# Graph network layers with segment-softmax edge aggregation into node tiles

A Trainium2 kernel in raw Bass, and a series of changes to it. Each change is traced through the code, then its result is given.

`Plan` builds one in-order queue per engine and turns tokens into semaphore waits. `edges` walks 49 blocks of 2048 edges against 49 node tiles, 97 steps merged as `i = t + b` with a closing merge for `steps`. In each step the vector engine writes `dl` and sixteen one-hot slices of `S`, the tensor engine multiplies them with message rows into `PA`, the scalar engine copies `PA` to `PS`, and the vector engine adds the sums of the step before into `net.acc`. For H of 8 or 1, `merge_1` computes differences of maxima in `sm`, `merge_exp` turns them into factors in `ac`, and `merge_2` applies these. The counters `sa` (vector, starts at 1), `sp` (tensor, starts at `KB`) and `sc` (scalar) order the engines.

## The inputs

The reference program's inputs, by name, type and shape:

~~~text
x: float32 [6250, 128]
src: int32 [100000]
dst: int32 [100000]
edge_attr_32: float32 [100000, 32]
edge_attr_4: float32 [100000, 4]
edge_weight: float32 [100000]
edge_weight_n2: float32 [100000]
L0_gnn_ln_gamma: float32 [128]
L0_gnn_ln_beta: float32 [128]
L0_gnn_W_in: float32 [128, 128]
L0_gnn_b_in: float32 [128]
L0_gnn_W_u: float32 [128, 8]
L0_gnn_b_u: float32 [8]
L0_gnn_W_v: float32 [128, 8]
L0_gnn_W_ff: float32 [128, 128]
L0_gnn_b_ff: float32 [128]
L1_gnn_W: float32 [128, 128]
L1_gnn_b: float32 [128]
L1_gnn_gamma: float32 [128]
L1_gnn_beta: float32 [128]
L2_gnn_W1: float32 [128, 128]
L2_gnn_as1: float32 [128]
L2_gnn_ad1: float32 [128]
L2_gnn_b1: float32 [128]
L2_gnn_W2: float32 [128, 128]
L2_gnn_as2: float32 [128]
L2_gnn_ad2: float32 [128]
L2_gnn_b2: float32 [128]
L3_gnn_rad_W1: float32 [32, 128]
L3_gnn_rad_b1: float32 [128]
L3_gnn_rad_W2: float32 [128, 128]
L3_gnn_rad_b2: float32 [128]
L3_gnn_sph_W1: float32 [4, 128]
L3_gnn_sph_b1: float32 [128]
L3_gnn_sph_W2: float32 [128, 128]
L3_gnn_sph_b2: float32 [128]
L3_gnn_Wq: float32 [4, 32, 32]
L3_gnn_Wk: float32 [4, 32, 32]
L3_gnn_Wv: float32 [4, 32, 32]
~~~

## The kernel

This version passes the check below. Parts that the changes do not touch are left out, as marked.

~~~python
from contextlib import ExitStack
import numpy as np
import concourse.bass as bass
from concourse import mybir
F32 = mybir.dt.float32
BF16 = mybir.dt.bfloat16
I32 = mybir.dt.int32
ALU = mybir.AluOpType
ACT = mybir.ActivationFunctionType
AX = mybir.AxisListType
N = 6250
E = 100000
D = 128
NT = 49
NB = 49
KB = 16
EB = 2048
EP = NB * EB
NP = NT * 128
TAIL = N - (NT - 1) * 128
BIG = 1.0e30
NOWHERE = 1000000
GROUPS = [(4 * g, min(4, NT - 4 * g)) for g in range(13)]
class Plan:
    def __init__(self, nc, ctx, name):
        self.nc, self.ctx, self.name = nc, ctx, name
        self.queues = {k: [] for k in ("sync", "gpsimd", "scalar", "vector", "tensor")}
        self.sems, self.counts, self.seen = {}, {}, {}
    def sem(self, key):
        if key not in self.sems:
            self.sems[key] = self.ctx.enter_context(self.nc.semaphore(f"{self.name}_{key}"))
            self.counts[key] = 0
        return self.sems[key]
    def _waits(self, eng, after):
        out, last = [], {}
        flat = [t for a in after if a for t in (a if isinstance(a, list) else [a])]
        for key, value in flat:
            last[key] = max(value, last.get(key, 0))
        for key, value in last.items():
            if self.seen.get((eng, key), 0) < value:
                self.seen[(eng, key)] = value
                out.append((self.sem(key), value))
        return out
    def op(self, eng, fn, after=()):
        sem = self.sem(eng)
        waits = self._waits(eng, after)
        self.counts[eng] += 1
        def emit(e):
            for s, v in waits:
                e.wait_ge(s, v)
            fn(e).then_inc(sem, 1)
        self.queues[eng].append(emit)
        return (eng, self.counts[eng])
    def dma(self, eng, slot, fn, after=()):
        sem = self.sem(slot)
        waits = self._waits(eng, after)
        self.counts[slot] += 16
        def emit(e):
            for s, v in waits:
                e.wait_ge(s, v)
            fn(e).then_inc(sem, 16)
        self.queues[eng].append(emit)
        return (slot, self.counts[slot])
    def raw(self, eng, fn, after=()):
        waits = self._waits(eng, after)
        def emit(e):
            for s, v in waits:
                e.wait_ge(s, v)
            fn(e)
        self.queues[eng].append(emit)
    def finish(self):
        for key, value in self.counts.items():
            if key not in self.queues:
                self.raw("sync", lambda e: None, [(key, value)])
        with self.nc.Block() as block:
            for eng, queue in self.queues.items():
                def run(e, queue=queue):
                    for emit in queue:
                        emit(e)
                on = {"sync": block.sync, "gpsimd": block.gpsimd, "scalar": block.scalar,
                      "vector": block.vector, "tensor": block.tensor}
                on[eng](run)
def row_bcast(ap, parts):
    return bass.AP(ap.tensor, ap.offset, [[0, parts], [1, ap.shape[0]]])
class Net:
# ... lines 86 to 105 left out
    def dram(self, name, shape, dt=F32):
        return self.nc.dram_tensor(name, shape, dt, kind="Internal").ap()
    def sb(self, name, shape, dt=F32, ctx=None):
        return (ctx or self.ctx).enter_context(self.nc.sbuf_tensor(name, shape, dt))
    def ps(self, name, shape, ctx):
        return ctx.enter_context(self.nc.psum_tensor(name, shape, F32))
# ... lines 112 to 190 left out
        def flat(t):
            return t[:].rearrange("p b k -> p (b k)")
# ... lines 193 to 215 left out
def nodes(net, kind, dinv=None):
    nc, io = net.nc, net.io
    nm = f"n{kind}"
    H = {0: 8, 1: 0, 2: 1, 3: 1, 4: 0}[kind]
    W = {0: 136, 1: 128, 2: 129, 3: 129, 4: 128}[kind]
    tab = net.tabs[str(kind)]
    with ExitStack() as c2:
        p = Plan(nc, net.ctx, nm)
        def load(name, shape, ap):
            t = net.sb(nm + name, shape, ctx=c2)
            return t, p.dma("sync", "w_" + name, lambda e: e.dma_start(t[:], ap))
        def col(ap):
            return ap.rearrange("(p o) -> p o", o=1)
# ... lines 229 to 255 left out
        if kind == 3:
            hsrc, hready = net.aux[:].rearrange("p (t c) -> p t c", c=128), [None] * NT
        else:
            rs, nb, n0 = layernorm(net, p, net.x, c2, nm + "l", ())
            hready = [p.op("scalar", lambda e, t=t: e.activation(hn[:, t, :], net.x[:, t, :], ACT.Relu, bias=nb[:, t:t + 1], scale=rs[:, t:t + 1]), [n0]) for t in range(NT)]
            if kind == 0:
                rs2, nb2, n2 = layernorm(net, p, hn, c2, nm + "m", [[x] for x in hready])
                hready = [p.op("scalar", lambda e, t=t: e.activation(hn[:, t, :], hn[:, t, :], ACT.Identity, bias=nb2[:, t:t + 1], scale=rs2[:, t:t + 1]), [n2]) for t in range(NT)]
            hsrc = hn
        hT = net.sb(nm + "hT", [128, 2, 512], ctx=c2)
        gT = net.sb(nm + "gT", [128, 2, 512], ctx=c2)
        TB = net.sb(nm + "TB", [128, 2, 4, W], ctx=c2)
        P1 = [net.ps(f"{nm}P1{i}", [128, 4, 128], c2) for i in range(2)]
        P2 = net.ps(nm + "P2", [128, 512], c2) if H else None
        P3 = [net.ps(f"{nm}P3{i}", [128, 512], c2) for i in range(3)]
        P4 = net.ps(nm + "P4", [128, 4, 16], c2) if H else None
        w = 2 * H
        accv = None if kind == 4 else net.acc[:, 0:NT * {0: 146, 1: 128, 2: 130, 3: 130}[kind]].rearrange("p (t c) -> p t c", t=NT)
        stored = [None, None]
        free1, free3 = [None, None], [None, None, None]
        free2 = free4 = None
        hTfree, gTfree = [None, None], [None, None]
        n3 = 0
        sv = net.sv if H else None
        def group(g, t0, nt):
            nonlocal free2, free4, n3
# ... lines 282 to 284 left out
            L = nt * 128
            if kind == 0:
                ev = p.op("vector", lambda e: e.tensor_scalar(hT[:, s, 0:L], P1[s][:, 0:nt, :].rearrange("p a b -> p (a b)"), gam[:], bet[:], ALU.mult, ALU.add), [a, hTfree[s]] + ready)
            else:
                ev = p.op("vector", lambda e: e.tensor_copy(hT[:, s, 0:L], P1[s][:, 0:nt, :].rearrange("p a b -> p (a b)")), [a, hTfree[s]])
            free1[s] = ev
            if H:
                a = p.op("tensor", lambda e: e.matmul(P2[:, 0:L], Wm[:], hT[:, s, 0:L], start=True, stop=True), [ev, free2] + ready)
                if kind == 0:
                    e2 = p.op("scalar", lambda e: e.activation(gT[:, s, 0:L], P2[:, 0:L], ACT.Identity, bias=bcol[:]), [a, gTfree[s]] + ready)
                else:
                    e2 = p.op("scalar", lambda e: e.copy(gT[:, s, 0:L], P2[:, 0:L]), [a, gTfree[s]])
                free2 = e2
            fin = []
            if kind == 4:
                for j in range(nt):
                    b = n3 % 3
                    n3 += 1
                    a = p.op("tensor", lambda e, b=b, j=j: e.matmul(P3[b][:, 0:384], hT[:, s, 128 * j:128 * j + 128], Wm[:], start=True, stop=True), [ev, *(free3[b] or []), *ready])
                    eng = "scalar" if j % 2 else "vector"
                    def out(to, b, lo, hi, eng=eng):
                        return lambda e: (e.copy if eng == "scalar" else e.tensor_copy)(to, P3[b][:, lo:hi])
                    c = p.op(eng, out(TB[:, s, j, :], b, 0, 128), [a, stored[s]])
                    d = p.op(eng, out(net.kv[:, (t0 + j) * 256:(t0 + j + 1) * 256], b, 128, 384))
                    free3[b] = [c, d]
                    fin += [c, d]
                hTfree[s] = a
            else:
                b = n3 % 3
                n3 += 1
# ... lines 315 to 320 left out
                elif kind == 1:
                    for j in range(nt):
                        c = p.op("vector", lambda e, b=b, j=j: e.tensor_scalar(TB[:, s, j, 0:128], P3[b][:, 128 * j:128 * j + 128], net.dinv[:, t0 + j:t0 + j + 1], None, ALU.mult), [a, stored[s]])
                    fin.append(p.op("scalar", lambda e: e.copy(accv[:, t0:t0 + nt, 0:128], TB[:, s, 0:nt, 0:128]), [c]))
                else:
                    c = p.op("vector", lambda e, src=src: e.tensor_copy(TB[:, s, 0:nt, 0:128], src), [a, stored[s]])
                    fin.append(p.op("scalar", lambda e: e.copy(accv[:, t0:t0 + nt, 0:128], TB[:, s, 0:nt, 0:128]), [c]))
                free3[b] = c
                fin.append(c)
                if H:
# ... lines 331 to 333 left out
                    if kind == 0:
                        c = p.op("vector", lambda e: e.tensor_tensor(TB[:, s, 0:nt, 128:136], P4[:, 0:nt, 0:8], burow[:].rearrange("p (a c) -> p a c", a=1).broadcast_to([128, nt, 8]), ALU.add), [a])
                    else:
                        c = p.op("vector", lambda e: e.tensor_copy(TB[:, s, 0:nt, 128:129], P4[:, 0:nt, 0:1]), [a])
                    d = p.op("vector", lambda e: e.tensor_copy(sv[:, t0:t0 + nt, 0:H], P4[:, 0:nt, H:2 * H]), [a])
# ... lines 339 to 355 left out
def edges(net, kind, m=None):
    nc = net.nc
    nm = f"e{kind}"
    H = {0: 8, 1: 0, 2: 1, 3: 1}[kind]
    WT = {0: 136, 1: 128, 2: 129, 3: 129}[kind]
    W = {0: 146, 1: 128, 2: 130, 3: 130}[kind]
    R = {0: 3, 1: 4, 2: 4, 3: 4}[kind]
    tab = net.tabs[str(kind)]
    with ExitStack() as c2:
        p = Plan(nc, net.ctx, nm)
        G = [net.sb(f"{nm}G{i}", [128, KB, max(WT, W) if H < 8 else WT], ctx=c2) for i in range(R)]
        S = [net.sb(f"{nm}S{i}", [128, KB, 128], ctx=c2) for i in range(2)]
        dl = net.sb(nm + "dl", [128, KB], ctx=c2)
        PA = net.ps(nm + "PA", [128, W], c2)
        PS = net.sb(nm + "PS", [128, W], ctx=c2)
        dum = net.sb(nm + "dum", [128, 1], ctx=c2)
        sa, sp, sc = p.sem("aggv"), p.sem("aggp"), p.sem("aggs")
        for k in ("aggv", "aggp", "aggs"):
            del p.counts[k]
        P1N = {0: 0, 1: 9, 8: 6}[H]
        P2N = {0: 1, 1: 2, 8: 4}[H]
        KA = P1N + 1 + KB + P2N
        CA = 2 if H else 1
        z0 = p.op("vector", lambda e: e.memset(PA[:], 0.0))
        if H:
            ST = [net.sb(f"{nm}ST{i}", [128, EB], BF16, ctx=c2) for i in range(2)]
            svb = net.sb(nm + "svb", [128, 3, NT * 8], BF16, ctx=c2)
            svr = net.sb(nm + "svr", [128, NT * 8], ctx=c2)
            DR = [net.sb(f"{nm}DR{i}", [128, EB], I32, ctx=c2) for i in range(2)]
            GR = [net.sb(f"{nm}GR{i}", [H, 2, 128], ctx=c2) for i in range(2)]
            EH, FF, BB, T1, T2 = [net.sb(nm + x, [128, H, KB], ctx=c2) for x in ("EH", "FF", "BB", "T1", "T2")]
            RF = net.sb(nm + "RF", [H, 129], ctx=c2)
            RB = net.sb(nm + "RB", [H, 129], ctx=c2)
            sm = net.sb(nm + "sm", [128, 16 + 4 * H], ctx=c2)
            ac = net.sb(nm + "ac", [128, 2 * H], ctx=c2)
            PX = net.ps(nm + "PX", [128, KB, H], c2)
            PT = [net.ps(f"{nm}PT{i}", [H, 128], c2) for i in range(2)]
            PC = net.ps(nm + "PC", [128, 2, H], c2)
            xv, xp = p.sem("expv"), p.sem("expp")
            del p.counts["expv"], p.counts["expp"]
            z1 = p.op("vector", lambda e: e.tensor_copy(svb[:, 0, :], net.svf))
# ... lines 397 to 400 left out
            z2 = p.op("vector", lambda e: e.memset(RF[:, 0:1], -BIG))
            z2 = p.op("vector", lambda e: e.memset(RB[:, 128:129], -BIG))
            p.raw("tensor", lambda e: e.sem_inc(xp, 1))
        if H == 8:
            MSG = [net.sb(f"{nm}M{i}", [128, KB, W], ctx=c2) for i in range(2)]
            MFH, MBH = [net.sb(nm + x, [128, H, KB], ctx=c2) for x in ("MFH", "MBH")]
            tmp = net.sb(nm + "tmp", [128, 136], ctx=c2)
            for i in range(2):
                z2 = p.op("vector", lambda e, i=i: e.memset(MSG[i][:, :, W - 1:W], 1.0))
        if H == 1:
            EX = [net.sb(f"{nm}EX{i}", [128, KB], ctx=c2) for i in range(2)]
        p.raw("tensor", lambda e: e.sem_inc(sp, KB))
        p.raw("vector", lambda e: e.sem_inc(sa, 1))
        hi = {k: {} for k in ("vector", "tensor", "scalar")}
        gfree, drfree, grfree = [None] * R, [None, None], [None, None]
        gtok, drtok, grtok, ready, rhs, scale = {}, {}, {}, {}, {}, {}
        last = {"scan": None, "EH": None}
        def gather(b):
            s = b % R
            for k in range(KB):
                gtok[b] = p.dma("gpsimd", f"g{s}", lambda e, k=k: e.indirect_dma_start(
                    G[s][:, k, 0:WT], None, tab, bass.IndirectOffsetOnAxis(net.srcS[:, b * KB + k:b * KB + k + 1], 0)), [gfree[s]])
        def load_dst(b):
            s = b % 2
            drtok[b] = p.dma("sync", f"dr{s}", lambda e: e.dma_start(DR[s][:], row_bcast(net.dstp[b * EB:(b + 1) * EB], 128)), [drfree[s]])
        def load_runs(b):
            s = b % 2
            grtok[b] = p.dma("sync", f"gr{s}", lambda e: e.dma_start(GR[s][:], bass.AP(net.gfr.tensor, net.gfr.offset + b * 128, [[0, H], [NB * 128, 2], [1, 128]])), [grfree[s]])
        def load_tile(b):
            for q in ("vector", "tensor", "scalar"):
                def emit(e, q=q):
                    hi[q][b] = e.value_load(net.t0[0:1, b:b + 1], min_val=0, max_val=NT - 1)
                p.raw(q, emit)
        def released(b):
            gfree[b % R] = p.op("vector", lambda e: e.memset(dum[:], 0.0))
            if b + R < NB:
                gather(b + R)
        def expand(b):
            dr = DR[b % 2]
            def one_v(e, st, t):
                e.tensor_scalar(st[:], dr[:], net.jt[:, bass.ds(t, 1)], None, ALU.is_equal).then_inc(xv, 1)
            def expand_v(e):
                lo, up = hi["vector"][b], hi["vector"][b + 1]
                if b:
                    e.wait_ge(xp, hi["vector"][b - 1] + (b + 1))
                one_v(e, ST[0], lo)
                with e.If(lo < up):
                    with e.Fori(lo + 1, up + 1) as t:
                        e.wait_ge(xp, t + b + (t > lo + 1))
                        one_v(e, ST[1], t)
            def one_p(e, st, t, first):
                e.wait_ge(xv, t + (b + 1))
                for k in range(KB):
                    for j in range(3):
                        i = e.matmul(PX[:, k, :], st[:, k:EB:KB], svb[:, j, bass.ds(t * 8, H)], start=first and k + j == 0, stop=False, skip_group_check=True)
                i.then_inc(xp, 1)
            def expand_p(e):
                lo, up = hi["tensor"][b], hi["tensor"][b + 1]
                one_p(e, ST[0], lo, True)
                with e.If(lo < up):
                    with e.Fori(lo + 1, up + 1) as t:
                        one_p(e, ST[1], t, False)
            p.raw("vector", expand_v, [drtok[b], z1])
            p.raw("tensor", expand_p, [z1, last["EH"]])
        def fl(t):
            return t[:].rearrange("p h k -> p (h k)")
        def copy_masks(b):
            if H > 1:
                p.op("scalar", lambda e: e.copy(MFH[:], m["MF"][:, b:b + 1, :].broadcast_to([128, H, KB])), [last["scan"]])
                last["mask"] = p.op("scalar", lambda e: e.copy(MBH[:], m["MB"][:, b:b + 1, :].broadcast_to([128, H, KB])))
        def scan(b):
            g = G[b % R]
            mf, mb = (fl(MFH), fl(MBH)) if H > 1 else (m["MF"][:, b, :], m["MB"][:, b, :])
            mk = last.get("mask")
            p.raw("vector", lambda e: e.wait_ge(xp, hi["vector"][b + 1] + (b + 2)))
            v = p.op("vector", lambda e: e.tensor_tensor(EH[:], g[:, :, 128:128 + H].rearrange("p k h -> p h k"), PX[:].rearrange("p k h -> p h k"), ALU.add), [gtok[b]])
            last["EH"] = drfree[b % 2] = v
            if b + 2 < NB:
# ... lines 479 to 487 left out
        def scan_across(b):
            gr = GR[b % 2]
            t1, t2 = last["turned"]
            r1 = p.op("vector", lambda e: e.tensor_tensor_scan(RF[:, 1:129], gr[:, 0, :], PT[0][:], -BIG, ALU.add, ALU.max), [t1, z2, grtok[b]])
            r2 = p.op("vector", lambda e: e.tensor_tensor_scan(RB[:, 0:128][:, ::-1], gr[:, 1, :][:, ::-1], PT[1][:, ::-1], -BIG, ALU.add, ALU.max), [t2])
            grfree[b % 2] = r2
            if b + 2 < NB:
                load_runs(b + 2)
            p.op("tensor", lambda e: e.matmul(PC[:, 0, :], RF[:, 0:128], net.ident[0:H, 0:H], start=True, stop=True), [r1])
            last["across"] = p.op("tensor", lambda e: e.matmul(PC[:, 1, :], RB[:, 1:129], net.ident[0:H, 0:H], start=True, stop=True), [r2])
        def weigh(b):
            g, c_ = G[b % R], last["across"]
            if H == 1:
                v = p.op("vector", lambda e: e.scalar_tensor_tensor(T1[:, 0, :], m["FM"][:, b, :], PC[:, 0, :], FF[:, 0, :], ALU.add, ALU.max), [c_])
                v = p.op("vector", lambda e: e.scalar_tensor_tensor(T2[:, 0, :], m["LM"][:, b, :], PC[:, 1, :], BB[:, 0, :], ALU.add, ALU.max), [c_])
            else:
                v = p.op("vector", lambda e: e.tensor_tensor(T1[:], m["FM"][:, b:b + 1, :].broadcast_to([128, H, KB]), PC[:, 0, :].rearrange("p (h o) -> p h o", o=1).broadcast_to([128, H, KB]), ALU.add), [c_])
                w = p.op("vector", lambda e: e.tensor_tensor(T2[:], m["LM"][:, b:b + 1, :].broadcast_to([128, H, KB]), PC[:, 1, :].rearrange("p (h o) -> p h o", o=1).broadcast_to([128, H, KB]), ALU.add), [c_])
                v = p.op("vector", lambda e: e.tensor_tensor(T1[:], T1[:], FF[:], ALU.max), [v])
                v = p.op("vector", lambda e: e.tensor_tensor(T2[:], T2[:], BB[:], ALU.max), [w])
            v = p.op("vector", lambda e: e.tensor_tensor(T1[:], T1[:], T2[:], ALU.max), [v])
            v = p.op("vector", lambda e: e.tensor_tensor(T2[:], EH[:], T1[:], ALU.subtract), [v])
            if H == 1:
                x = EX[b % 2]
                ex = p.op("scalar", lambda e: e.activation(x[:], T2[:, 0, :], ACT.Exp), [v])
                p.op("vector", lambda e: e.memset(g[:, :, 128:129], 1.0))
                v = p.op("vector", lambda e: e.tensor_copy(g[:, :, 129], T1[:, 0, :]))
                ready[b], rhs[b], scale[b] = [v, ex], [g[:, k, 0:W] for k in range(KB)], x
            else:
                M = MSG[b % 2]
                ex = p.op("scalar", lambda e: e.activation(M[:, :, 128:128 + H], T2[:].rearrange("p h k -> p k h"), ACT.Exp), [v])
                il = p.op("scalar", lambda e: e.copy(M[:, :, 128 + 2 * H], m["isl"][:, b, :]))
                p.op("vector", lambda e: e.tensor_tensor(M[:, :, 128 + H:128 + 2 * H], T1[:].rearrange("p h k -> p k h"), m["isl"][:, b, :].rearrange("p (k o) -> p k o", o=1).broadcast_to([128, KB, H]), ALU.mult))
                v = p.op("vector", lambda e: e.tensor_tensor(
                    M[:, :, 0:128].rearrange("p k (d h) -> p k d h", h=H), g[:, :, 0:128].rearrange("p k (d h) -> p k d h", h=H),
                    M[:, :, 128:128 + H].rearrange("p k (o h) -> p k o h", o=1).broadcast_to([128, KB, 128 // H, H]), ALU.mult), [ex, il])
                gfree[b % R] = v
                if b + R < NB:
                    gather(b + R)
                ready[b], rhs[b], scale[b] = [v], [M[:, k, :] for k in range(KB)], None
        def merge_1(e, i, n, at):
            e.wait_ge(sc, i * CA + 1)
            def done(ins, wait=True):
                n[0] += 1
                ins.then_inc(sa, 1)
                if wait:
                    e.wait_ge(sa, i * KA + (n[0] + 1))
            if not H:
                return
            Am = net.acc[:, bass.ds(at * W + 128 + H, H)]
            Mb, mx, d1, d2 = [sm[:, 16 + H * q:16 + H * q + H] for q in range(4)]
            d12 = sm[:, 16 + 2 * H:16 + 4 * H]
            if H == 8:
                done(e.tensor_scalar(sm[:, 0:1], PS[:, 144:145], -1.0, BIG, ALU.add, ALU.mult))
                done(e.tensor_scalar(Mb, PS[:, 136:144], sm[:, 0:1], None, ALU.add))
            else:
                done(e.tensor_scalar(sm[:, 0:1], PS[:, 128:129], 0.0, None, ALU.is_equal))
                done(e.tensor_tensor(sm[:, 1:2], PS[:, 128:129], sm[:, 0:1], ALU.add))
                done(e.reciprocal(sm[:, 2:3], sm[:, 1:2]))
                done(e.tensor_tensor(sm[:, 3:4], PS[:, 129:130], sm[:, 2:3], ALU.mult))
                done(e.scalar_tensor_tensor(Mb, sm[:, 0:1], -BIG, sm[:, 3:4], ALU.mult, ALU.add))
            done(e.tensor_tensor(mx, Am, Mb, ALU.max))
            done(e.tensor_tensor(d1, Am, mx, ALU.subtract), False)
            done(e.tensor_tensor(d2, Mb, mx, ALU.subtract))
            done(e.tensor_scalar(Am, mx, 1.0, None, ALU.mult), False)
            assert n[0] == P1N
        def merge_2(e, i, n, at):
            def done(ins, wait=True):
                n[0] += 1
                ins.then_inc(sa, 1)
                if wait:
                    e.wait_ge(sa, i * KA + (n[0] + 1))
            if not H:
                A = net.acc[:, bass.ds(at * W, W)]
                done(e.tensor_tensor(A, A, PS[:], ALU.add), False)
                return
            e.wait_ge(sc, i * CA + 2)
            An = net.acc[:, bass.ds(at * W, 128 + H)]
            if H > 1:
                An3 = An.rearrange("p (d h) -> p d h", h=H)
                nh = 128 // H + 1
                done(e.tensor_tensor(An3, An3, ac[:, 0:H].rearrange("p (o h) -> p o h", o=1).broadcast_to([128, nh, H]), ALU.mult), False)
                done(e.tensor_tensor(tmp[:].rearrange("p (d h) -> p d h", h=H), PS[:, 0:128 + H].rearrange("p (d h) -> p d h", h=H), ac[:, H:2 * H].rearrange("p (o h) -> p o h", o=1).broadcast_to([128, nh, H]), ALU.mult))
                done(e.tensor_tensor(An, An, tmp[:], ALU.add), False)
                Ac = net.acc[:, bass.ds(at * W + W - 1, 1)]
                done(e.tensor_tensor(Ac, Ac, PS[:, W - 1:W], ALU.add), False)
            else:
                done(e.tensor_scalar(An, An, ac[:, 0:1], None, ALU.mult))
                done(e.scalar_tensor_tensor(An, PS[:, 0:129], ac[:, 1:2], An, ALU.mult, ALU.add), False)
        def merge_exp(e, i):
            e.wait_ge(sa, i * KA + P1N)
            e.activation(ac[:], sm[:, 16 + 2 * H:16 + 4 * H], ACT.Exp).then_inc(sc, 1)
        def copy_sums(e, i):
            e.wait_ge(sp, i * KB + KB)
            e.wait_ge(sa, i * KA + 1)
            e.copy(PS[:], PA[:]).then_inc(sc, 1)
            if H:
                merge_exp(e, i)
        def step_v(e, b, t, s, at, free):
            i, n = t + b, [0]
            merge_1(e, i, n, at)
            e.tensor_scalar(dl[:], net.dstS[:, b, :], net.tb[:, bass.ds(t, 1)], None, ALU.subtract).then_inc(sa, 1)
            e.wait_ge(sa, i * KA + (P1N + 2))
            if free is not None:
                e.wait_ge(sp, free)
            for k in range(KB):
                if scale[b] is None:
                    x = e.tensor_scalar(s[:, k, :], net.iota[:], dl[:, k:k + 1], None, ALU.is_equal)
                else:
                    x = e.tensor_scalar(s[:, k, :], net.iota[:], dl[:, k:k + 1], scale[b][:, k:k + 1], ALU.is_equal, ALU.mult)
                x.then_inc(sa, 1)
            n[0] += 1 + KB
            merge_2(e, i, n, at)
            assert n[0] == KA, n
        def step_p(e, b, t, s):
            i = t + b
            e.wait_ge(sc, i * CA + 1)
            for k in range(KB):
                if k % 4 == 0:
                    e.wait_ge(sa, i * KA + (P1N + 2 + k + 4))
                e.matmul(PA[:], s[:, k, :], rhs[b][k], start=(k == 0), stop=(k == KB - 1)).then_inc(sp, 1)
        def first_step(b):
            def free(e):
                return (hi["vector"][b - 1] + (b - 1)) * KB + 2 * KB if b else None
            p.raw("vector", lambda e: step_v(e, b, hi["vector"][b], S[0], hi["vector"][b], free(e)), ready[b])
            p.raw("tensor", lambda e: step_p(e, b, hi["tensor"][b], S[0]), ready[b])
            p.raw("scalar", lambda e: copy_sums(e, hi["scalar"][b] + b))
        def other_steps(b):
            def on(q, body):
                def emit(e):
                    lo, up = hi[q][b], hi[q][b + 1]
                    with e.If(lo < up):
                        with e.Fori(lo + 1, up + 1) as t:
                            body(e, lo, t)
                p.raw(q, emit)
            on("vector", lambda e, lo, t: step_v(e, b, t, S[1], t - 1, (t + b) * KB + (t > lo + 1) * KB))
            on("tensor", lambda e, lo, t: step_p(e, b, t, S[1]))
            on("scalar", lambda e, lo, t: copy_sums(e, t + b))
        for b in range(min(R, NB)):
            gather(b)
        for b in range(3):
            load_tile(b)
        p.raw("scalar", lambda e: None, [z0])
        if H:
            for b in range(2):
                load_dst(b)
                load_runs(b)
            copy_masks(0)
            expand(0)
            scan(0)
            expand(1)
            scan_across(0)
            weigh(0)
        for b in range(NB):
            if b + 3 <= NB:
                load_tile(b + 3)
            more = H and b + 1 < NB
            if more:
                copy_masks(b + 1)
            if not H:
                ready[b], rhs[b], scale[b] = [gtok[b]], [G[b % R][:, k, 0:W] for k in range(KB)], None
            first_step(b)
            if b and H < 8:
                released(b - 1)
            if more:
                scan(b + 1)
            if H and b + 2 < NB:
                expand(b + 2)
            if more:
                scan_across(b + 1)
            other_steps(b)
            if more:
                weigh(b + 1)
        steps, n, n2 = NB + NT - 1, [0], [P1N]
        p.raw("scalar", lambda e: copy_sums(e, steps))
        p.raw("vector", lambda e: merge_1(e, steps, n, NT - 1))
        p.raw("vector", lambda e: merge_2(e, steps, n2, NT - 1))
        p.finish()
def final_attention(net, kind):
    nc, io = net.nc, net.io
    nm = f"f{kind}"
    H = 8 if kind == 0 else 1
    W = 146 if kind == 0 else 130
    A = net.acc[:, 0:NT * W].rearrange("p (t c) -> p t c", t=NT)
    with ExitStack() as c2:
        p = Plan(nc, net.ctx, nm)
        rd = net.sb(nm + "rd", [128, NT, H], ctx=c2)
        r2 = net.sb(nm + "r2", [128, NT, H], ctx=c2)
        bias = net.sb(nm + "b", [128, 128], ctx=c2)
        bname = {0: "L0_gnn_b_ff", 2: "L2_gnn_b1", 3: "L2_gnn_b2"}[kind]
        lb = p.dma("sync", "b", lambda e: e.dma_start(bias[:], row_bcast(io[bname], 128)))
        v = p.op("vector", lambda e: e.tensor_scalar(r2[:], A[:, :, 128:128 + H], 0.0, None, ALU.is_equal))
        v = p.op("vector", lambda e: e.tensor_tensor(rd[:], r2[:], A[:, :, 128:128 + H], ALU.add), [v])
        v = p.op("vector", lambda e: e.reciprocal(rd[:], rd[:]), [v])
        if kind != 0:
            o = net.sb(nm + "o", [128, NT, 128], ctx=c2)
            for t in range(NT):
                p.op("vector", lambda e, t=t: e.scalar_tensor_tensor(o[:, t, :], A[:, t, 0:128], rd[:, t, :], bias[:], ALU.mult, ALU.add), [v, lb])
            last = ("vector", p.counts["vector"])
            if kind == 2:
                p.op("scalar", lambda e: e.activation(net.aux[:], o[:].rearrange("p t c -> p (t c)"), ACT.Relu), [last])
            else:
                p.op("vector", lambda e: e.tensor_tensor(net.x[:], net.x[:], o[:], ALU.add), [last])
            p.finish()
            return
        Wf = net.sb(nm + "Wf", [128, 128], ctx=c2)
        lw = p.dma("sync", "w", lambda e: e.dma_start(Wf[:], io["L0_gnn_W_ff"]))
        o = net.sb(nm + "o", [128, 3, 128], ctx=c2)
        oT = net.sb(nm + "oT", [128, 3, 128], ctx=c2)
        P1 = [net.ps(f"{nm}p{i}", [128, 128], c2) for i in range(3)]
        P2 = [net.ps(f"{nm}q{i}", [128, 128], c2) for i in range(3)]
        dg = net.sb(nm + "dg", [128, NT], ctx=c2)
        c = p.op("vector", lambda e: e.tensor_scalar(dg[:], A[:, :, W - 1], 1.0, None, ALU.add))
        c = p.op("scalar", lambda e: e.activation(dg[:], dg[:], ACT.Sqrt), [c])
        p.op("vector", lambda e: e.reciprocal(net.dinv[:], dg[:]), [c])
        xb = None
        for t in range(NT):
            xb = p.op("gpsimd", lambda e, t=t: e.tensor_tensor(net.x[:, t, :], net.x[:, t, :], bias[:], ALU.add), [lb])
        free = [[None] * 3 for _ in range(3)]
        free3 = [None] * 3
        for t in range(NT):
            s = t % 3
            a = p.op("vector", lambda e, t=t, s=s: e.tensor_tensor(o[:, s, :].rearrange("p (d h) -> p d h", h=8), A[:, t, 0:128].rearrange("p (d h) -> p d h", h=8), rd[:, t:t + 1, :].broadcast_to([128, 16, 8]), ALU.mult), [v, free[0][s]])
            b = p.op("tensor", lambda e, s=s: e.transpose(P1[s][:], o[:, s, :], net.ident[:]), [a, free[1][s]])
            free[0][s] = b
            c = p.op("scalar", lambda e, s=s: e.copy(oT[:, s, :], P1[s][:]), [b, free[2][s]])
            free[1][s] = c
            d = p.op("tensor", lambda e, s=s: e.matmul(P2[s][:], oT[:, s, :], Wf[:], start=True, stop=True), [c, lw, free3[s]])
            free[2][s] = d
            f = p.op("vector", lambda e, t=t, s=s: e.tensor_tensor(net.x[:, t, :], net.x[:, t, :], P2[s][:], ALU.add), [d, xb])
            free3[s] = f
        p.finish()
def final_conv(net):
    nc, io = net.nc, net.io
    A = net.acc[:, 0:NT * 128].rearrange("p (t c) -> p t c", t=NT)
    with ExitStack() as c2:
        p = Plan(nc, net.ctx, "f1")
        rows = net.sb("f1r", [128, 3, 128], ctx=c2)
        lb = [p.dma("sync", "b", lambda e, j=j, n=n: e.dma_start(rows[:, j, :], row_bcast(io[n], 128)))
              for j, n in enumerate(("L1_gnn_b", "L1_gnn_gamma", "L1_gnn_beta"))][-1]
        ones = net.sb("f1o", [128, 2, 128], ctx=c2)
# ... lines 729 to 731 left out
        PM = net.ps("f1pm", [128, 128], c2)
        PV = net.ps("f1pv", [128, 128], c2)
# ... lines 734 to 736 left out
        for t in range(NT):
            a = p.op("vector", lambda e, t=t: e.scalar_tensor_tensor(A[:, t, :], A[:, t, :], net.dinv[:, t:t + 1], rows[:, 0, :], ALU.mult, ALU.add), [lb])
            q = p.op("tensor", lambda e, t=t: e.matmul(PM[:], ones[:, int(t == NT - 1), :], A[:, t, :], start=(t == 0), stop=(t == NT - 1)), [a, o])
        v = p.op("vector", lambda e: e.tensor_scalar(mean[:], PM[:], 1.0 / N, None, ALU.mult), [q])
        for t in range(NT):
            a = p.op("vector", lambda e, t=t: e.tensor_tensor(A[:, t, :], A[:, t, :], mean[:], ALU.subtract), [v])
            s = p.op("scalar", lambda e, t=t: e.activation(sq[:, t, :], A[:, t, :], ACT.Square), [a])
            q = p.op("tensor", lambda e, t=t: e.matmul(PV[:], ones[:, int(t == NT - 1), :], sq[:, t, :], start=(t == 0), stop=(t == NT - 1)), [s])
        s = p.op("scalar", lambda e: e.activation(mean[:], PV[:], ACT.Sqrt, bias=net.eps[:], scale=1.0 / N), [q])
        v = p.op("vector", lambda e: e.reciprocal(mean[:], mean[:]), [s])
        v = p.op("vector", lambda e: e.tensor_tensor(mean[:], mean[:], rows[:, 1, :], ALU.mult), [v])
        v = p.op("vector", lambda e: e.tensor_tensor(A, A, mean[:].rearrange("p (o c) -> p o c", o=1).broadcast_to([128, NT, 128]), ALU.mult), [v])
        v = p.op("vector", lambda e: e.tensor_tensor(A, A, rows[:, 2:3, :].broadcast_to([128, NT, 128]), ALU.add), [v])
        v = p.op("vector", lambda e: e.scalar_tensor_tensor(net.x[:].rearrange("p t c -> p (t c)"), net.acc[:, 0:NT * 128], 0.0, net.x[:].rearrange("p t c -> p (t c)"), ALU.max, ALU.add), [v])
        p.finish()
def pairs(net):
    nc, io = net.nc, net.io
    nm = "pr"
    R, RA, KH, EH, NH = 8, 4, 4, 512, 196
    tab = net.tabs["4"]
    with ExitStack() as c2:
# ... lines 758 to 762 left out
        G = [sb(f"G{i}", [128, KH, 128]) for i in range(R)]
        MSG = [sb(f"MSG{i}", [128, KH, 128]) for i in range(2)]
        OUT = [sb(f"OUT{i}", [128, KH, 128]) for i in range(3)]
        EQ = [sb(f"EQ{i}", [128, KH, 128]) for i in range(3)]
        ST = sb("ST", [128, EH])
        DR = [sb(f"DR{i}", [128, EH], I32) for i in range(3)]
        SR = [sb(f"SR{i}", [128, EH], I32) for i in range(3)]
        EA = [sb(f"EA{i}", [36, EH]) for i in range(3)]
# ... lines 771 to 785 left out
        PQ = [net.ps(f"{nm}PQ{i}", [128, KH, 256], c2) for i in range(2)]
        PH = [net.ps(f"{nm}PH{i}", [128, 512], c2) for i in range(2)]
        PW = net.ps(nm + "PW", [128, 512], c2)
        PS = net.ps(nm + "PS", [128, 4, 128], c2)
        xv, xp = p.sem("expv"), p.sem("expp")
        for k in ("expv", "expp"):
            del p.counts[k]
# ... lines 793 to 796 left out
            def turn(ready, out, last):
                for j in range(7):
                    q = p.op("tensor", lambda e, j=j: e.transpose(PH[0][:, 0:112], rf[:, j, :], net.ident[0:112, 0:112]), [ready, last])
                    last = p.op("vector", lambda e, j=j: e.tensor_copy(out[:, 112 * j:112 * j + 112], PH[0][:, 0:112]), [q])
                return last
# ... lines 802 to 828 left out
        lo_ = p.op("gpsimd", lambda e: e.affine_select(out=low[:], in_=one[:], compare_op=ALU.is_gt, fill=0.0, base=0, pattern=[[-1, 128]], channel_multiplier=1), [z1])
        p.raw("tensor", lambda e: e.sem_inc(xp, 1))
        hi = {"vector": {}, "tensor": {}}
        gfree, gtok, rtok, etok = [None] * R, {}, {}, {}
# ... lines 833 to 836 left out
        def gather(b, after=()):
            s = b % R
            for k in range(KH):
                gtok[b] = p.dma("gpsimd", f"g{s}", lambda e, k=k: e.indirect_dma_start(
                    G[s][:, k, :], None, tab, bass.IndirectOffsetOnAxis(srcC[:, b * KH + k:b * KH + k + 1], 0)), [gfree[s], *after])
        def load(b):
            s = b % 3
            rtok[b] = [p.dma("sync", f"dr{s}", lambda e: e.dma_start(DR[s][:], row_bcast(net.dstp[b * EH:(b + 1) * EH], 128)), [rfree[s]]),
                       p.dma("sync", f"sr{s}", lambda e: e.dma_start(SR[s][:], row_bcast(net.srcp[b * EH:(b + 1) * EH], 128)), [rfree[s]])]
            etok[b] = p.dma("sync", f"ea{s}", lambda e: e.dma_start(EA[s][:], net.attr[:, b * EH:(b + 1) * EH]), [eafree[s]])
        def load_tile(b):
            for q in ("vector", "tensor"):
                def emit(e, q=q):
                    hi[q][b] = e.value_load(t0h[0:1, b:b + 1], min_val=0, max_val=NT - 1)
                p.raw(q, emit, [tready])
        def expand(b):
            dr, pq = DR[b % 3], PQ[b % 2]
            def one_v(e, t):
                e.wait_ge(xp, t + (b + 1))
                e.tensor_scalar(ST[:], dr[:], net.jt[:, bass.ds(t, 1)], None, ALU.is_equal).then_inc(xv, 1)
            def one_p(e, t, first):
                e.wait_ge(xv, t + (b + 1))
                for k in range(KH):
                    i = e.matmul(pq[:, k, :], ST[:, k * 128:k * 128 + 128], net.kv[:, bass.ds(t * 256, 256)], start=first and k % 2 == 0, stop=False, skip_group_check=True)
                i.then_inc(xp, 1)
            def expand_v(e):
                one_v(e, hi["vector"][b])
                with e.If(hi["vector"][b] < hi["vector"][b + 1]):
                    with e.Fori(hi["vector"][b] + 1, hi["vector"][b + 1] + 1) as t:
                        one_v(e, t)
            def expand_p(e):
                one_p(e, hi["tensor"][b], True)
                with e.If(hi["tensor"][b] < hi["tensor"][b + 1]):
                    with e.Fori(hi["tensor"][b] + 1, hi["tensor"][b + 1] + 1) as t:
                        one_p(e, t, False)
            p.raw("vector", expand_v, [rtok[b][0]])
            p.raw("tensor", expand_p, [pqf[b % 2]])
        def hidden(b):
            ea, h = EA[b % 3], b % 2
            a1 = p.op("tensor", lambda e: e.matmul(PH[0][:], w1[0:32, :], ea[0:32, :], start=True, stop=True), [etok[b], phf[0], *ready])
            a2 = p.op("tensor", lambda e: e.matmul(PH[1][:], w1[32:36, :], ea[32:36, :], start=True, stop=True), [phf[1]])
            eafree[b % 3] = a2
            phf[0] = p.op("scalar", lambda e: e.activation(hr[:, h, :], PH[0][:], ACT.Silu, bias=b1[:, 0:1]), [a1, hf[h], *ready])
            phf[1] = hid[b] = p.op("scalar", lambda e: e.activation(hs[:, h, :], PH[1][:], ACT.Silu, bias=b1[:, 1:2]), [a2])
# ... lines 881 to 893 left out
        def filters(b):
            h = b % 2
            for k in range(KH):
                q = slice(128 * k, 128 * k + 128)
                p.op("tensor", lambda e, q=q: e.matmul(PW[:, q], hr[:, h, q], w2[:, 0, :], start=True, stop=False, skip_group_check=True), [hid[b], pwf])
                hf[h] = p.op("tensor", lambda e, q=q: e.matmul(PW[:, q], hs[:, h, q], w2[:, 1, :], start=False, stop=True, skip_group_check=True))
        def weigh(b):
            nonlocal pwf
            g, pq, ms = G[b % R], PQ[b % 2], MSG[b % 2]
            u4 = u[:].rearrange("p (a c) -> p a c", c=128)
            a3 = al[:].rearrange("p (a h) -> p a h", h=4)
            pwf = p.op("vector", lambda e: e.tensor_tensor(u[:], PW[:], bb[:].rearrange("p a c -> p (a c)"), ALU.add), [hf[b % 2]])
            p.raw("vector", lambda e: e.wait_ge(xp, hi["vector"][b + 1] + (b + 2)))
            v = p.op("vector", lambda e: e.tensor_tensor(u4, u4, pq[:, :, 0:128], ALU.mult), [pwf])
            gfree[b % R] = v = p.op("vector", lambda e: e.tensor_tensor(u4, u4, g[:], ALU.mult), [v, gtok[b]])
            v = p.op("vector", lambda e: e.tensor_reduce(al[:], u[:].rearrange("p (a c) -> p a c", c=32), AX.X, ALU.add), [v])
            v = p.op("vector", lambda e: e.tensor_tensor(a3, a3, pm[:, b * KH:b * KH + KH].rearrange("p (a o) -> p a o", o=1).broadcast_to([128, KH, 4]), ALU.mult), [v])
            pqf[b % 2] = msg[b] = p.op("vector", lambda e: e.tensor_tensor(
                ms[:].rearrange("p a (h c) -> p a h c", c=32), pq[:, :, 128:256].rearrange("p a (h c) -> p a h c", c=32),
                al[:].rearrange("p (a h o) -> p a h o", h=4, o=1).broadcast_to([128, KH, 4, 32]), ALU.mult), [v, msgf[b % 2]])
# ... lines 914 to 950 left out
        L = [G[0:RA], G[RA:2 * RA]]
# ... lines 952 to 985 left out
FLOATS = ["x", "edge_weight", "edge_weight_n2", "L0_gnn_ln_gamma", "L0_gnn_ln_beta", "L0_gnn_W_in", "L0_gnn_b_in",
# ... lines 987 to 991 left out
def kernel(**inputs):
# ... lines 993 to 1001 left out
    for n, a in arrays.items():
        maps[f"in_{n}"] = a
        io[n] = nc.dram_tensor(f"in_{n}", a.shape, _mybir.dt.from_np(a.dtype), kind="ExternalInput").ap()
    io["out"] = nc.dram_tensor("out_x", (N, D), _mybir.dt.float32, kind="ExternalOutput").ap()
# ... lines 1006 to 1009 left out
~~~

## The check

Each version is built for the chip and then run in the instruction-level simulator with its race detector on. The run must end, and the outputs must be finite and agree with the reference within bounds. A version can fail by a data race (a PSUM bank conflict among them), a semaphore race, a deadlock, NaN or inf, wrong values, a read of memory that it has not written, or a refusal by the build. The simulator fills memory that was never written with NaN and refuses most reads of bytes that still belong to an earlier tile.

## Change 1, to the kernel above

~~~diff
--- before.py
+++ after.py
@@ -512,7 +512,9 @@
                 ex = p.op("scalar", lambda e: e.activation(x[:], T2[:, 0, :], ACT.Exp), [v])
                 p.op("vector", lambda e: e.memset(g[:, :, 128:129], 1.0))
                 v = p.op("vector", lambda e: e.tensor_copy(g[:, :, 129], T1[:, 0, :]))
-                ready[b], rhs[b], scale[b] = [v, ex], [g[:, k, 0:W] for k in range(KB)], x
+                for k in range(KB):
+                    rows = p.op("scalar", lambda e, k=k: e.activation(g[:, k, 0:W], g[:, k, 0:W], ACT.Copy, scale=x[:, k:k + 1]), [v, ex])
+                ready[b], rhs[b] = [rows], [g[:, k, 0:W] for k in range(KB)]
             else:
                 M = MSG[b % 2]
                 ex = p.op("scalar", lambda e: e.activation(M[:, :, 128:128 + H], T2[:].rearrange("p h k -> p k h"), ACT.Exp), [v])
@@ -524,7 +526,7 @@
                 gfree[b % R] = v
                 if b + R < NB:
                     gather(b + R)
-                ready[b], rhs[b], scale[b] = [v], [M[:, k, :] for k in range(KB)], None
+                ready[b], rhs[b] = [v], [M[:, k, :] for k in range(KB)]
         def merge_1(e, i, n, at):
             e.wait_ge(sc, i * CA + 1)
             def done(ins, wait=True):
@@ -550,7 +552,7 @@
             done(e.tensor_tensor(d1, Am, mx, ALU.subtract), False)
             done(e.tensor_tensor(d2, Mb, mx, ALU.subtract))
             done(e.tensor_scalar(Am, mx, 1.0, None, ALU.mult), False)
-            assert n[0] == P1N
+            assert n[0] == 1 + KB + P1N
         def merge_2(e, i, n, at):
             def done(ins, wait=True):
                 n[0] += 1
@@ -575,7 +577,7 @@
                 done(e.tensor_scalar(An, An, ac[:, 0:1], None, ALU.mult))
                 done(e.scalar_tensor_tensor(An, PS[:, 0:129], ac[:, 1:2], An, ALU.mult, ALU.add), False)
         def merge_exp(e, i):
-            e.wait_ge(sa, i * KA + P1N)
+            e.wait_ge(sa, i * KA + (1 + KB + P1N))
             e.activation(ac[:], sm[:, 16 + 2 * H:16 + 4 * H], ACT.Exp).then_inc(sc, 1)
         def copy_sums(e, i):
             e.wait_ge(sp, i * KB + KB)
@@ -584,19 +586,16 @@
             if H:
                 merge_exp(e, i)
         def step_v(e, b, t, s, at, free):
-            i, n = t + b, [0]
-            merge_1(e, i, n, at)
+            i, n = t + b, [1 + KB]
+            if not H:
+                e.wait_ge(sa, i * KA + 1)
             e.tensor_scalar(dl[:], net.dstS[:, b, :], net.tb[:, bass.ds(t, 1)], None, ALU.subtract).then_inc(sa, 1)
-            e.wait_ge(sa, i * KA + (P1N + 2))
+            e.wait_ge(sa, i * KA + 2)
             if free is not None:
                 e.wait_ge(sp, free)
             for k in range(KB):
-                if scale[b] is None:
-                    x = e.tensor_scalar(s[:, k, :], net.iota[:], dl[:, k:k + 1], None, ALU.is_equal)
-                else:
-                    x = e.tensor_scalar(s[:, k, :], net.iota[:], dl[:, k:k + 1], scale[b][:, k:k + 1], ALU.is_equal, ALU.mult)
-                x.then_inc(sa, 1)
-            n[0] += 1 + KB
+                e.tensor_scalar(s[:, k, :], net.iota[:], dl[:, k:k + 1], None, ALU.is_equal).then_inc(sa, 1)
+            merge_1(e, i, n, at)
             merge_2(e, i, n, at)
             assert n[0] == KA, n
         def step_p(e, b, t, s):
@@ -604,12 +603,12 @@
             e.wait_ge(sc, i * CA + 1)
             for k in range(KB):
                 if k % 4 == 0:
-                    e.wait_ge(sa, i * KA + (P1N + 2 + k + 4))
+                    e.wait_ge(sa, i * KA + (k + 6))
                 e.matmul(PA[:], s[:, k, :], rhs[b][k], start=(k == 0), stop=(k == KB - 1)).then_inc(sp, 1)
         def first_step(b):
             def free(e):
                 return (hi["vector"][b - 1] + (b - 1)) * KB + 2 * KB if b else None
-            p.raw("vector", lambda e: step_v(e, b, hi["vector"][b], S[0], hi["vector"][b], free(e)), ready[b])
+            p.raw("vector", lambda e: step_v(e, b, hi["vector"][b], S[0], hi["vector"][b], free(e)))
             p.raw("tensor", lambda e: step_p(e, b, hi["tensor"][b], S[0]), ready[b])
             p.raw("scalar", lambda e: copy_sums(e, hi["scalar"][b] + b))
         def other_steps(b):
@@ -645,7 +644,7 @@
             if more:
                 copy_masks(b + 1)
             if not H:
-                ready[b], rhs[b], scale[b] = [gtok[b]], [G[b % R][:, k, 0:W] for k in range(KB)], None
+                ready[b], rhs[b] = [gtok[b]], [G[b % R][:, k, 0:W] for k in range(KB)]
             first_step(b)
             if b and H < 8:
                 released(b - 1)
@@ -658,10 +657,12 @@
             other_steps(b)
             if more:
                 weigh(b + 1)
-        steps, n, n2 = NB + NT - 1, [0], [P1N]
+        steps, n = NB + NT - 1, [1 + KB]
         p.raw("scalar", lambda e: copy_sums(e, steps))
+        p.raw("vector", lambda e: e.wait_ge(sc, steps * CA + 1))
+        p.raw("vector", lambda e: e.sem_inc(sa, 1 + KB))
         p.raw("vector", lambda e: merge_1(e, steps, n, NT - 1))
-        p.raw("vector", lambda e: merge_2(e, steps, n2, NT - 1))
+        p.raw("vector", lambda e: merge_2(e, steps, n, NT - 1))
         p.finish()
 def final_attention(net, kind):
     nc, io = net.nc, net.io
~~~

The change moves `merge_1` behind the one-hot writes in `step_v`, scales the rows of `G` on the scalar engine when H is 1, and renumbers the `sa` waits. Two things are to be checked: whether every `sa` wait, the closing merge's included, names the count its producer reaches in the new order, and whether `dl`, `T2` and `EX` are rewritten only after their last readers finish.

Step i starts with `sa` at `i * KA + 1`. `dl` makes it +2, and one-hot k makes it +(k + 3). `step_p` waits for +(k + 6), which is one-hot k + 3. `merge_1` starts with `n` at 17, and its first increment gives +19, equal to `n[0] + 1` with `n[0]` at 18. `d2` is increment `P1N - 1` of `merge_1` and gives 18 + `P1N` - 1 = `1 + KB + P1N`, the value in `merge_exp`. At the close, `sem_inc(sa, 1 + KB)` stands in for the 17 missing increments. It follows a wait for `sc`, so the closing `copy_sums` has already passed its own `sa` wait.

With H of 8 or 1, the first `done` of `merge_1` waits past all sixteen readers of `dl`; with H of 0, `e.wait_ge(sa, i * KA + 1)` does so. For H of 1, `T2` is read by `ex`, ahead of block b's first `copy_sums` on the strict-FIFO scalar engine; `merge_1` waits for that copy before `weigh(b + 1)` writes `T2`. For H of 8 the message product waits for `ex`. `EX[b % 2]` returns in `weigh(b + 2)`, behind a `copy_sums` whose `sp` wait covers block b's matmuls, themselves behind `rows`.

Verdict: it passes the check.

Result: the version passed the check.

## Change 2, on top of change 1

~~~diff
--- before.py
+++ after.py
@@ -512,9 +512,9 @@
                 ex = p.op("scalar", lambda e: e.activation(x[:], T2[:, 0, :], ACT.Exp), [v])
                 p.op("vector", lambda e: e.memset(g[:, :, 128:129], 1.0))
                 v = p.op("vector", lambda e: e.tensor_copy(g[:, :, 129], T1[:, 0, :]))
-                for k in range(KB):
-                    rows = p.op("scalar", lambda e, k=k: e.activation(g[:, k, 0:W], g[:, k, 0:W], ACT.Copy, scale=x[:, k:k + 1]), [v, ex])
-                ready[b], rhs[b] = [rows], [g[:, k, 0:W] for k in range(KB)]
+                p.raw("scalar", lambda e: copy_sums(e, hi["scalar"][b] + b))
+                rows = [p.op("scalar", lambda e, k=k: e.activation(g[:, k, 0:W], g[:, k, 0:W], ACT.Copy, scale=x[:, k:k + 1]), [v, ex]) for k in range(KB)]
+                ready[b], rhs[b] = rows, [g[:, k, 0:W] for k in range(KB)]
             else:
                 M = MSG[b % 2]
                 ex = p.op("scalar", lambda e: e.activation(M[:, :, 128:128 + H], T2[:].rearrange("p h k -> p k h"), ACT.Exp), [v])
@@ -583,8 +583,6 @@
             e.wait_ge(sp, i * KB + KB)
             e.wait_ge(sa, i * KA + 1)
             e.copy(PS[:], PA[:]).then_inc(sc, 1)
-            if H:
-                merge_exp(e, i)
         def step_v(e, b, t, s, at, free):
             i, n = t + b, [1 + KB]
             if not H:
@@ -598,19 +596,26 @@
             merge_1(e, i, n, at)
             merge_2(e, i, n, at)
             assert n[0] == KA, n
-        def step_p(e, b, t, s):
+        def step_p(e, b, t, s, rows=None):
             i = t + b
             e.wait_ge(sc, i * CA + 1)
             for k in range(KB):
                 if k % 4 == 0:
                     e.wait_ge(sa, i * KA + (k + 6))
+                    if rows:
+                        e.wait_ge(p.sem("scalar"), rows[k + 3][1])
                 e.matmul(PA[:], s[:, k, :], rhs[b][k], start=(k == 0), stop=(k == KB - 1)).then_inc(sp, 1)
         def first_step(b):
             def free(e):
                 return (hi["vector"][b - 1] + (b - 1)) * KB + 2 * KB if b else None
             p.raw("vector", lambda e: step_v(e, b, hi["vector"][b], S[0], hi["vector"][b], free(e)))
-            p.raw("tensor", lambda e: step_p(e, b, hi["tensor"][b], S[0]), ready[b])
-            p.raw("scalar", lambda e: copy_sums(e, hi["scalar"][b] + b))
+            if H == 1:
+                p.raw("tensor", lambda e: step_p(e, b, hi["tensor"][b], S[0], ready[b]))
+            else:
+                p.raw("tensor", lambda e: step_p(e, b, hi["tensor"][b], S[0]), ready[b])
+                p.raw("scalar", lambda e: copy_sums(e, hi["scalar"][b] + b))
+            if H:
+                p.raw("scalar", lambda e: merge_exp(e, hi["scalar"][b] + b))
         def other_steps(b):
             def on(q, body):
                 def emit(e):
@@ -621,7 +626,11 @@
                 p.raw(q, emit)
             on("vector", lambda e, lo, t: step_v(e, b, t, S[1], t - 1, (t + b) * KB + (t > lo + 1) * KB))
             on("tensor", lambda e, lo, t: step_p(e, b, t, S[1]))
-            on("scalar", lambda e, lo, t: copy_sums(e, t + b))
+            def others_s(e, lo, t):
+                copy_sums(e, t + b)
+                if H:
+                    merge_exp(e, t + b)
+            on("scalar", others_s)
         for b in range(min(R, NB)):
             gather(b)
         for b in range(3):
@@ -659,6 +668,8 @@
                 weigh(b + 1)
         steps, n = NB + NT - 1, [1 + KB]
         p.raw("scalar", lambda e: copy_sums(e, steps))
+        if H:
+            p.raw("scalar", lambda e: merge_exp(e, steps))
         p.raw("vector", lambda e: e.wait_ge(sc, steps * CA + 1))
         p.raw("vector", lambda e: e.sem_inc(sa, 1 + KB))
         p.raw("vector", lambda e: merge_1(e, steps, n, NT - 1))
~~~

The change splits `merge_exp` from `copy_sums`, queues the first `copy_sums` of a block inside `weigh` when H is 1, and lets `step_p` wait for scaled rows four at a time. Two things are to be checked: whether `copy_sums` in its new queue position waits only on work that can finish without it, and whether each matmul's row of `G` is scaled before it is read.

For H of 1, `copy_sums(e, hi["scalar"][b] + b)` now stands in `weigh(b)`, between `ex` and the sixteen scalings. It waits for `sp` at `i * KB + KB` and `sa` at `i * KA + 1`, with i the first step of block b. Both counts are met by steps through i - 1, which belong to block b - 1 and the blocks before it; for block 0 they are 16 and 1, the starting values. Those steps use rows scaled in `weigh(b - 1)` or before and `merge_exp` calls queued earlier on the scalar engine. `ex` waits for `v`, which the vector queue holds behind `other_steps(b - 1)`. `sc` still alternates copy, then exponential, since `merge_exp` for i is queued in `first_step(b)`.

`rows` holds sixteen scalar tokens with rising counts. Before matmuls k to k + 3, `step_p` waits for `rows[k + 3][1]`, with k of 0, 4, 8 and 12. The Trainium skill's PSUM page calls the scalar queue strict FIFO, so that count covers the three scalings ahead of it. The wait at k of 12 covers row 15. `other_steps(b)` passes no `rows`, but its matmuls follow that wait on the same tensor queue.

Verdict: it passes the check.

Result: the version passed the check.

## Change 3, to the kernel above

~~~diff
--- before.py
+++ after.py
@@ -604,7 +604,7 @@
             e.wait_ge(sc, i * CA + 1)
             for k in range(KB):
                 if k % 4 == 0:
-                    e.wait_ge(sa, i * KA + (P1N + 2 + k + 4))
+                    e.wait_ge(sa, i * KA + (k + 6))
                 e.matmul(PA[:], s[:, k, :], rhs[b][k], start=(k == 0), stop=(k == KB - 1)).then_inc(sp, 1)
         def first_step(b):
             def free(e):
~~~

The change replaces the `sa` value that `step_p` waits for before each four matmuls, `P1N + 2 + k + 4` above `i * KA`, by `k + 6`. Two things are to be checked: whether that count is reached only after `s[:, k, :]` to `s[:, k + 3, :]` are written for every H, and whether those slices stay unwritten by `step_v` until the matmuls have read them.

`step_v` calls `merge_1` first, then writes `dl`, then the one-hots. For H of 8, `P1N` is 6 and `sa` starts a step at `i * KA + 1`. `merge_1` brings it to +7, `dl` to +8, one-hot 0 to +9 and one-hot 3 to +12. For k of 0 the new wait is +6, which `d2` satisfies, before `Am`, `dl` or any one-hot. For k of 4 it is +10, reached at one-hot 1. The count comes too early for H of 8, and for H of 1, where `P1N` is 9; for H of 0 it is the old number.

In block 0, `free` is None, so between `merge_1` and the first write of `S[0]` the vector engine waits only for `sa` at +8, its own `dl`. No vector wait there names `sp` for this step. The first matmul, `start=(k == 0)`, needs `ready[0]`, `sc` at `i * CA + 1` and `sa` at +6, all available before one-hot 0 is issued.

The matmul reads `s[:, 0, :]` of `S[0]` while the vector engine is free to write that slice, with nothing ordering the two: a data race. On a chip the matmul would also take in slices that do not yet hold this step's one-hots.

Verdict: it fails with a data race.

Result: the version failed with a data race.

~~~text
RaceCondition: Single-core race (core 0)
WRITE(e0S0) without proper synchronization with prior op READ(e0S0) which is PE instruction #361, but this WRITE is only synchronized with PE instructions through #360.
Prior Instruction I-19950 :  PE Matmult wait:S[e0_aggv]>=R[PE_tmp_19947] out=[dt.float32@e0PA_set:[[146, 128], [1, 146]]] in=[dt.float32@e0M0_set:[[2336, 128], [1, 146]], dt.float32@e0S0_set:[[2048, 128], [1, 128]]] start_tensor_calc=True stop_tensor_calc=False tile_size=(128, 128) tile_position=(0, 0)  update:S[e0_aggp]++1
[cut]
~~~

## Change 4, on top of change 1

~~~diff
--- before.py
+++ after.py
@@ -413,7 +413,7 @@
         p.raw("vector", lambda e: e.sem_inc(sa, 1))
         hi = {k: {} for k in ("vector", "tensor", "scalar")}
         gfree, drfree, grfree = [None] * R, [None, None], [None, None]
-        gtok, drtok, grtok, ready, rhs, scale = {}, {}, {}, {}, {}, {}
+        gtok, drtok, grtok, ready, rhs = {}, {}, {}, {}, {}
         last = {"scan": None, "EH": None}
         def gather(b):
             s = b % R
@@ -587,8 +587,6 @@
                 merge_exp(e, i)
         def step_v(e, b, t, s, at, free):
             i, n = t + b, [1 + KB]
-            if not H:
-                e.wait_ge(sa, i * KA + 1)
             e.tensor_scalar(dl[:], net.dstS[:, b, :], net.tb[:, bass.ds(t, 1)], None, ALU.subtract).then_inc(sa, 1)
             e.wait_ge(sa, i * KA + 2)
             if free is not None:
~~~

The change drops the unused-looking `scale` dictionary and removes the wait on `sa` that `step_v` made before writing `dl` when H is 0. Two things are to be checked: whether the previous step's one-hot instructions have finished reading `dl` before it is rewritten, and whether consecutive `merge_2` additions to the same columns of `net.acc` remain ordered.

With H of 0, `P1N` is 0 and `KA` is 18. Step i - 1 starts with `sa` at c = `(i - 1) * 18 + 1`. `dl` makes it c + 1, and the vector engine waits for that. Sixteen one-hots then read columns of `dl` and bring it to c + 17. `merge_1` waits only for `sc`, whose `copy_sums(i - 1)` asked for `sa` at c, before those reads. `merge_2` adds once through `done(..., False)`, without a wait. Step i then writes `dl` straight away: the last `sa` count the vector engine waited for is c + 1, the old write of `dl`. From block 0's first step into the loop over t, all sixteen reads of `dl`, the first one-hot's included, are unordered against the new write: a data race.

The additions to `net.acc` stay ordered. `merge_1` of step i waits for `copy_sums(i)`, which waits for `sa` at `i * KA + 1`, the increment of the previous `merge_2`.

What breaks is the check's demand for a semaphore within one engine. The Trainium skill's VectorE page says one intervening instruction removes the measured same-engine read-after-write hazard; here a write follows a read, and the `merge_2` add lies between.

Verdict: it fails with a data race.

Result: the version failed with a data race.

~~~text
RaceCondition: Single-core race (core 0)
WRITE(e1dl) without proper synchronization with prior op READ(e1dl) which is DVE instruction #3977, but this WRITE is only synchronized with DVE instructions through #3976.
Prior Instruction I-38260 : DVE TensorScalarPtr wait:S[e1_aggv]>=R[DVE_tmp_38257] out=[dt.float32@e1S0_set:[[2048, 128], [1, 128]]] in=[dt.float32@iota_set:[[128, 128], [1, 128]], dt.float32@e1dl_set:[[16, 128], [1, 1]]] op0=AluOpType.is_equal reverse0=False op1=AluOpType.bypass reverse1=False apply_transpose=False is_tensor_scalar_addr=False is_scalar_tensor_tensor=False is_tensor_tensor_scan=False negate_second_output=False  update:S[e1_aggv]++1
[cut]
~~~

## Change 5, on top of change 1

~~~diff
--- before.py
+++ after.py
@@ -413,7 +413,7 @@
         p.raw("vector", lambda e: e.sem_inc(sa, 1))
         hi = {k: {} for k in ("vector", "tensor", "scalar")}
         gfree, drfree, grfree = [None] * R, [None, None], [None, None]
-        gtok, drtok, grtok, ready, rhs, scale = {}, {}, {}, {}, {}, {}
+        gtok, drtok, grtok, ready, rhs = {}, {}, {}, {}, {}
         last = {"scan": None, "EH": None}
         def gather(b):
             s = b % R
@@ -603,12 +603,12 @@
             e.wait_ge(sc, i * CA + 1)
             for k in range(KB):
                 if k % 4 == 0:
-                    e.wait_ge(sa, i * KA + (k + 6))
+                    e.wait_ge(sa, i * KA + (P1N + 2 + k + 4))
                 e.matmul(PA[:], s[:, k, :], rhs[b][k], start=(k == 0), stop=(k == KB - 1)).then_inc(sp, 1)
         def first_step(b):
             def free(e):
                 return (hi["vector"][b - 1] + (b - 1)) * KB + 2 * KB if b else None
-            p.raw("vector", lambda e: step_v(e, b, hi["vector"][b], S[0], hi["vector"][b], free(e)))
+            p.raw("vector", lambda e: step_v(e, b, hi["vector"][b], S[0], hi["vector"][b], free(e)), ready[b])
             p.raw("tensor", lambda e: step_p(e, b, hi["tensor"][b], S[0]), ready[b])
             p.raw("scalar", lambda e: copy_sums(e, hi["scalar"][b] + b))
         def other_steps(b):
~~~

The change drops the `scale` dictionary, raises the `sa` count in `step_p` by `P1N`, and makes the vector engine wait for `ready[b]` before a block's first step. Two things are to be checked: whether `sa` can reach the count for `k` of 12 without needing the matmuls that wait for it, and whether the instructions behind `ready[b]` can finish without that `step_v`.

In the version it starts from, `step_v` counts `dl` to `i * KA + 2`, the one-hots to +18 and `merge_1` to +(18 + `P1N`). The new wait for k of 12 is +(`P1N` + 18): the end of `merge_1`, +24 for H of 8, +27 for H of 1, and one-hot 15 for H of 0. Every value is at least +(k + 6), so the four slices are written. To get there the vector engine needs `sp` only for earlier users of the slot, and `sc` at `i * CA + 1`. `copy_sums(i)` gives that from `sp` at `i * KB + KB`, the matmuls of step i - 1. None of step i's matmuls is needed.

For H of 8, `ready[b]` is the product `v` in `weigh(b)`, ahead of `first_step(b)` on the vector queue. For H of 1 it is the last scaling, which follows `ex` on the scalar queue and precedes that block's `copy_sums`; its vector input `v` also lies in `weigh(b)`. For H of 0 it is `gtok[b]`. The first four gathers have no predecessor, and `gather(b)` later waits for the `dum` memset of `released(b - 4)`, queued right after `first_step(b - 3)`. Each can finish without this `step_v`.

Verdict: it passes the check.

Result: the version passed the check.

## Change 6, on top of change 2

~~~diff
--- before.py
+++ after.py
@@ -413,7 +413,7 @@
         p.raw("vector", lambda e: e.sem_inc(sa, 1))
         hi = {k: {} for k in ("vector", "tensor", "scalar")}
         gfree, drfree, grfree = [None] * R, [None, None], [None, None]
-        gtok, drtok, grtok, ready, rhs, scale = {}, {}, {}, {}, {}, {}
+        gtok, drtok, grtok, ready, rhs = {}, {}, {}, {}, {}
         last = {"scan": None, "EH": None}
         def gather(b):
             s = b % R
@@ -577,7 +577,7 @@
                 done(e.tensor_scalar(An, An, ac[:, 0:1], None, ALU.mult))
                 done(e.scalar_tensor_tensor(An, PS[:, 0:129], ac[:, 1:2], An, ALU.mult, ALU.add), False)
         def merge_exp(e, i):
-            e.wait_ge(sa, i * KA + (1 + KB + P1N))
+            e.wait_ge(sa, i * KA + P1N)
             e.activation(ac[:], sm[:, 16 + 2 * H:16 + 4 * H], ACT.Exp).then_inc(sc, 1)
         def copy_sums(e, i):
             e.wait_ge(sp, i * KB + KB)
~~~

The change removes the `scale` dictionary and lowers the value of `sa` that `merge_exp` waits for from `i * KA + (1 + KB + P1N)` to `i * KA + P1N`. Two things are to be checked: whether `d1` and `d2` of step i are in `sm` when that count is reached, and whether the closing `merge_exp` follows its `merge_1` given `sem_inc(sa, 1 + KB)`.

In the version it starts from, `step_v` writes `dl` and sixteen one-hots before `merge_1`. For H of 8 a step starts with `sa` at `i * KA + 1`; `dl` makes it +2, one-hot 3 +6, one-hot 15 +18, `d1` +22 and `d2` +23. `P1N` is 6, so the new wait is met at one-hot 3, with seventeen increments still to come before `d2` is in `sm`. In step 0, `copy_sums` needs only the starting counts of `sp` and `sa`, and `merge_exp` is next on the scalar queue. `merge_1` cannot begin until that copy raises `sc`, and then has `sm[:, 0:1]`, `Mb` and `mx` to finish, each with its own wait, before `d1`. The activation therefore reads `sm[:, 32:48]` when nothing has been written there.

At the close, `sem_inc(sa, 1 + KB)` raises `sa` to `steps * KA + 18`, past `steps * KA + 6`, before `merge_1` starts. There `merge_exp` is free to use the differences of the step before, a second fault.

Step 0 comes first. It reads columns 32 to 47 of `sm` unwritten, which the check refuses.

Verdict: it reads memory that it has not written, or goes out of bounds.

Result: the version read memory that it had not written, or went out of bounds.

~~~text
RuntimeError: Attempt to read data for sbuf tensor e0sm (id: 82) accessed memory that's uninitialized
~~~
